# A change to a kernel

A Trainium2 kernel in raw Bass. Each change is traced through the code before it is run; then its result is given, and at the end why.

## The inputs

From the reference program:

~~~python
kernel_name = 'mk_prb_d4_jaxref_r8_775e81'
~~~

The reference program's inputs, by name, type and shape:

~~~text
L0_attn_inputs: float32 [16, 256, 128]
L0_attn_W_in: float32 [128, 512]
L0_attn_K_conv: float32 [4, 1, 256]
L0_attn_b_conv: float32 [256]
L0_attn_W_x: float32 [128, 96]
L0_attn_W_dt: float32 [64, 256]
L0_attn_b_dt: float32 [256]
L0_attn_A_log: float32 [256, 16]
L0_attn_D: float32 [256]
L0_attn_W_out: float32 [256, 128]
L0_attn_b_out: float32 [128]
L0_ffn_norm_weight: float32 [128]
L0_ffn_router_weight: float32 [16, 128]
L0_ffn_router_bias: float32 [16]
L0_ffn_fc1_weight: float32 [12, 512, 128]
L0_ffn_fc1_bias: float32 [12, 512]
L0_ffn_fc2_weight: float32 [12, 128, 512]
L0_ffn_fc2_bias: float32 [12, 128]
L0_ffn_constant_vectors: float32 [2, 128]
L1_attn_Wq: float32 [128, 128]
L1_attn_bq: float32 [128]
L1_attn_Wk: float32 [128, 128]
L1_attn_bk: float32 [128]
L1_attn_Wv: float32 [128, 128]
L1_attn_bv: float32 [128]
L1_attn_Wo: float32 [128, 128]
L1_attn_bo: float32 [128]
L1_ffn_w1: float32 [8, 352, 128]
L1_ffn_w2: float32 [8, 128, 352]
L1_ffn_w3: float32 [8, 352, 128]
L1_ffn_new_w1: float32 [1, 352, 128]
L1_ffn_new_w2: float32 [1, 128, 352]
L1_ffn_new_w3: float32 [1, 352, 128]
L1_ffn_gate_weight: float32 [8, 128]
L1_ffn_new_gate_weight: float32 [1, 128]
L1_ffn_gate_bias: float32 [1]
L2_attn_w_qkv: float32 [128, 384]
L2_attn_b_qkv: float32 [384]
L2_attn_a_q: float32 [8, 16]
L2_attn_b_q: float32 [16, 8]
L2_attn_a_v: float32 [8, 16]
L2_attn_b_v: float32 [16, 8]
L2_attn_w_proj: float32 [128, 128]
L2_attn_b_proj: float32 [128]
L2_ffn_ln_g: float32 [128]
L2_ffn_ln_b: float32 [128]
L2_ffn_attn_w: float32 [128, 128]
L2_ffn_attn_b: float32 [128]
L2_ffn_gate_w: float32 [128, 8]
L2_ffn_w1: float32 [8, 128, 512]
L2_ffn_b1: float32 [8, 512]
L2_ffn_w2: float32 [8, 512, 128]
L2_ffn_b2: float32 [8, 128]
L2_ffn_next_w: float32 [128, 128]
L2_ffn_next_b: float32 [128]
L3_attn_ln_g: float32 [128]
L3_attn_ln_b: float32 [128]
L3_attn_W_in: float32 [128, 640]
L3_attn_b_in: float32 [640]
L3_attn_W_out: float32 [256, 128]
L3_attn_b_out: float32 [128]
L3_attn_gamma_q: float32 [128]
L3_attn_beta_q: float32 [128]
L3_attn_gamma_k: float32 [128]
L3_attn_beta_k: float32 [128]
L3_ffn_wg: float32 [128, 8]
L3_ffn_w1: float32 [8, 128, 512]
L3_ffn_b1: float32 [8, 512]
L3_ffn_w2: float32 [8, 512, 128]
L3_ffn_b2: float32 [8, 128]
~~~

## The kernel

This version passes the check below. Parts that the changes do not touch are left out, as marked.

~~~python
from collections import namedtuple
from contextlib import ExitStack, contextmanager
import concourse.bass as bass
from concourse import mybir
F32 = mybir.dt.float32
BF16 = mybir.dt.bfloat16
I32 = mybir.dt.int32
ALU = mybir.AluOpType
ACT = mybir.ActivationFunctionType
AX_X = mybir.AxisListType.X
P = 128
D = 128
BATCH, T = 16, 256
N = BATCH * T
NT = N // P
QT = T // P
# ... lines 17 to 21 left out
EXP_CENTRE = 2e-6
DI, DS, DTR, TAPS = 256, 16, 64, 4
DC = DI // P
# ... lines 25 to 35 left out
    def __init__(self, eng, sem, base=0):
        self.eng, self.sem, self.base, self.n = eng, sem, base, 0
    def add(self, ins):
        self.n += 1
        ins.then_inc(self.sem, 1)
    def wait(self):
        self.eng.wait_ge(self.sem, self.base + self.n)
    def step(self, ins):
        self.add(ins)
        self.wait()
@contextmanager
def section(nc, title, *names):
    sems = [nc.alloc_semaphore(f"{title}_{n}") for n in names]
    with ExitStack() as ctx:
        def sb(name, shape, dt=F32):
            return ctx.enter_context(nc.sbuf_tensor(f"{title}_{name}", shape, dt))
        yield namedtuple("Section", names + ("sems", "sb"))(*sems, sems, sb)
    nc.clear_and_free_semaphores(sems)
    nc.all_engine_barrier()
def rows(ap):
    return ap.rearrange("p a b -> p (a b)")
# ... lines 57 to 59 left out
        def _(sp):
            sp.dma_start(g.x[:], t["x"].rearrange("(t p) d -> p t d", p=P)).then_inc(s.x_in, 16)
            sp.wait_ge(s.x_in, 16)
# ... lines 63 to 82 left out
def normalise(nc, g, title, src, dst, dst_t, kind, scale_col=None, bias_col=None, w_row=None):
    G = 4
    with section(nc, title, "cols_in", "stats_done", "aggr_done", "var_ready", "std_ready", "rstd_step", "xn_ready",
# ... lines 86 to 94 left out
        with nc.Block() as block:
            @block.sync
            def _(sp):
                nonlocal n_cols
                for c, col in enumerate((scale_col, bias_col)):
                    if col is not None:
                        sp.dma_start(cols[:, c:c + 1], col).then_inc(s.cols_in, 16)
                        n_cols += 16
                if w_row is not None:
                    sp.dma_start(wr[:], w_row.to_broadcast([P, D])).then_inc(s.cols_in, 16)
                    n_cols += 16
# ... lines 106 to 138 left out
            def _(pe):
                for i in range(NT):
                    pe.wait_ge(s.xn_ready, i + 1)
                    ins = nc.tensor.transpose(g.ps[:, i // G, (i % G) * P:(i % G + 1) * P], dst[:, i, :], g.ident[:])
                    if i % G == G - 1:
                        ins.then_inc(s.turned, 1)
            @block.scalar
            def _(act):
# ... lines 147 to 150 left out
                for b in range(NT // G):
                    act.wait_ge(s.turned, b + 1)
                    to = dst_t[:, b * G * P:(b + 1) * G * P]
                    if scale_col is not None:
                        nc.scalar.activation(to, g.ps[:, b, :], ACT.Identity, scale=cols[:, 0:1],
                                             bias=cols[:, 1:2]).then_inc(s.t_ready, 1)
                    else:
                        nc.scalar.copy(to, g.ps[:, b, :]).then_inc(s.t_ready, 1)
                act.wait_ge(s.t_ready, NT // G)
def mamba_in(nc, g, t, u, gate):
    XZ = 8
    with section(nc, "conv", "w_in", "xz_ready", "conv_step", "act_done") as s:
# ... lines 163 to 166 left out
        with nc.Block() as block:
            @block.sync
            def _(sp):
                for dst, src in ((w, "m_w_in"), (taps, "m_taps"), (bc, "m_b_conv")):
                    sp.dma_start(dst[:], t[src]).then_inc(s.w_in, 16)
# ... lines 172 to 188 left out
            def _(dve):
                dve.wait_ge(s.w_in, 48)
                dve.sem_inc(s.conv_step, 2 * XZ)
                def body(b, p):
# ... lines 193 to 195 left out
                    for k, shift in ((1, 0), (0, -1), (2, 1), (3, 2)):
# ... lines 197 to 207 left out
                        if shift != 2:
                            step.wait()
# ... lines 210 to 212 left out
            def _(act):
                act.wait_ge(s.w_in, 48)
                nc.scalar.preload_act_table(ACT.Silu)
                act.sem_inc(s.act_done, 2)
                def body(b, p):
                    act.wait_ge(s.xz_ready, b + 1)
                    nc.scalar.activation(gate[:, :, bass.ds(b * T, T)],
                                         g.ps[:, 2 * p + 1, :].rearrange("p (c t) -> p c t", c=DC), ACT.Silu)
                    act.wait_ge(s.conv_step, b * XZ + 3 * XZ)
                    for c in range(DC):
                        ins = nc.scalar.activation(u[:, c, bass.ds(b * T, T)], acc[:, p, c, :], ACT.Silu,
# ... lines 224 to 266 stand in the diff
                pool.wait_ge(s.sel_fill, 1)
                for q in range(3):
                    v = sel[2 * DS * q:2 * DS * (q + 1), :, :]
                    nc.gpsimd.affine_select(out=v, in_=v, compare_op=ALU.not_equal, fill=1.0, base=0,
# ... lines 271 to 407 stand in the diff
    with section(nc, title, "w_in", "zeroed", "iota_done", "logits_ready", "step", "shift_ready", "exp_ready",
                 "chosen_ready", "pos_ready", "rows_ready", "scattered") as s:
        W = s.sb("router", [P, E])
        bias = s.sb("bias", [P, E])
        rev = s.sb("rev", [P, E])
        lg = s.sb("lg", [P, NT, E])
        p = s.sb("p", [P, NT, E])
# ... lines 415 to 441 left out
        with nc.Block() as block:
            @block.sync
            def _(sp):
                sp.dma_start(W[:], t[router]).then_inc(s.w_in, 16)
                if title == "route0":
                    sp.dma_start(bias[:], t["f0_router_b"].to_broadcast([P, E])).then_inc(s.w_in, 16)
                if title == "route1":
                    sp.dma_start(bias[:], t["f1_gate_b"].to_broadcast([P, E])).then_inc(s.w_in, 16)
                rep = n_rows * D // P // 512
                sp.dma_start(disp.rearrange("(p r) d -> p (r d)", p=P).rearrange("p (r c) -> p r c", c=512),
                             g.zeros[:, None, :].to_broadcast([P, rep, 512])).then_inc(s.zeroed, 16)
            n_w = 32 if title in ("route0", "route1") else 16
            @block.tensor
            def _(pe):
# ... lines 456 to 461 left out
                ch = chosen[:].rearrange("p t e -> p (t e)")
                nc.tensor.matmul(g.ps[:, 1, 0:NT * E], g.before[:], ch, start=True, stop=True)
                nc.tensor.matmul(g.ps[:, 2, 0:NT * E], g.ones_b[:], ch, start=True, stop=True).then_inc(s.pos_ready, 1)
            @block.scalar
            def _(act):
                if title == "route0":
# ... lines 468 to 470 left out
                    nc.scalar.activation(val[:, 1, :], sm[:], ACT.Sigmoid, scale=-1.0).then_inc(s.exp_ready, 1)
# ... lines 472 to 476 left out
            def _(dve):
# ... lines 478 to 483 left out
                c.wait()
# ... lines 485 to 494 left out
                if title != "route0":
                    dve.sem_inc(s.shift_ready, 1)
# ... lines 497 to 590 left out
def experts(nc, g, t, title, packed, n_exp, cap, disp, ybuf, func):
    CT, HC = cap // P, cap // 2
    W2, B1, B2, WN = FC * P, 2 * FC * P, 2 * FC * P + FC, 2 * FC * P + FC + D
    H = 2 * FC
# ... lines 595 to 601 left out
        w_in, x_in, stored = (s.w_in0, s.w_in1), (s.x_in0, s.x_in1), (s.stored0, s.stored1)
        y_ps = g.ps[:, 6:8, :].rearrange("p k c -> p (k c)")[:, 0:CT * D].rearrange("p (t d) -> p t d", d=D)
        t_ps = g.ps[:, 4:6, :].rearrange("p k c -> p (k c)")[:, 0:cap]
        def each(eng, body):
            with eng.Fori(0, n_exp // 2 - 1) as it:
                for p in range(2):
                    body(it * 2 + p, it, p, False)
            body(n_exp - 2, n_exp // 2 - 1, 0, False)
            body(n_exp - 1, n_exp // 2 - 1, 1, True)
        with nc.Block() as block:
            @block.sync
            def _(sp):
                def body(e, it, p, last):
                    sp.wait_ge(s.turned, e + 1)
                    sp.dma_start(xin[:, p], disp[bass.ds(e * cap, cap), :].rearrange("(t p) d -> p t d", p=P)
                                 ).then_inc(x_in[p], 16)
                    sp.wait_ge(s.y_out, e + 1)
                    sp.dma_start(w[:, p], t[packed][bass.ds(e, 1)].rearrange("a p n -> (a p) n")).then_inc(w_in[p], 16)
                each(sp, body)
# ... lines 621 to 677 left out
            def _(pool):
                def body(e, it, p, last):
                    pool.wait_ge(s.y_out, e + 3)
                    pool.dma_start(ybuf[bass.ds(e * cap, cap), :].rearrange("(t p) d -> p t d", p=P),
                                   yo[:, p]).then_inc(stored[p], 16)
                each(pool, body)
                for p in range(2):
                    pool.wait_ge(stored[p], n_exp // 2 * 16)
# ... lines 686 to 694 left out
            def _(sp):
                if xr is not None:
                    sp.dma_start(cv[:], t["f0_const"].to_broadcast([P, 2, D])).then_inc(s.cv_in, 16)
            @block.gpsimd
            def _(pool):
                for i in range(NT):
                    for k in range(top):
                        pool.indirect_dma_start(gb[:, k, i, :], None, ybuf,
                                                bass.IndirectOffsetOnAxis(ap=r.rows_i[:, k, i:i + 1], axis=0),
                                                bounds_check=ybuf.shape[0] - 1,
                                                oob_is_err=False).then_inc(gathered[i // GRP], 16)
# ... lines 706 to 725 left out
def grouped(nc, g, t, disp, ybuf, r):
    NJ = TILES1
    with section(nc, "grouped", "w_in", "x_in0", "x_in1", "turned", "xt_ready", "ab_ready", "a_ready", "h_ready",
# ... lines 729 to 738 left out
        def each(eng, body):
            with eng.Fori(0, NJ // 2 - 1) as it:
                for p in range(2):
                    body(it * 2 + p, it, p, False)
            body(NJ - 2, NJ // 2 - 1, 0, False)
            body(NJ - 1, NJ // 2 - 1, 1, True)
        with nc.Block() as block:
            @block.sync
            def _(sp):
                sp.dma_start(w13[:], t["f1_w13"]).then_inc(s.w_in, 16)
                sp.dma_start(w2[:], t["f1_w2"]).then_inc(s.w_in, 16)
                def body(j, it, p, last):
                    sp.wait_ge(s.turned, j + 1)
                    sp.dma_start(xin[:, p, :], disp[bass.ds(j * P, P), :]).then_inc(x_in[p], 16)
                each(sp, body)
            @block.tensor
            def _(pe):
# ... lines 756 to 771 left out
                def body(j, it, p, last):
# ... lines 773 to 788 left out
                    ins.then_inc(s.y_ready, 1)
# ... lines 790 to 793 left out
            def _(act):
                nc.scalar.preload_act_table(ACT.Silu)
                act.sem_inc(s.ht_ready, 2)
                def body(j, it, p, last):
# ... lines 798 to 804 left out
                    nc.scalar.copy(ht[0:n, p, 2, :], g.ps[0:n, 4 * p + 3, 2 * P:3 * P]).then_inc(s.ht_ready, 1)
                each(act, body)
            @block.vector
            def _(dve):
                dve.sem_inc(s.y_out, 2)
                dve.sem_inc(s.h_ready, 2)
# ... lines 811 to 813 left out
                def body(j, it, p, last):
# ... lines 815 to 820 left out
                    dve.wait_ge(s.y_ready, j + 1)
# ... lines 822 to 826 left out
            def _(pool):
                def body(j, it, p, last):
                    pool.wait_ge(s.y_out, j + 3)
                    pool.dma_start(ybuf[bass.ds(j * P, P), :], yo[:, p, :]).then_inc(stored[p], 16)
                each(pool, body)
                for p in range(2):
                    pool.wait_ge(stored[p], NJ // 2 * 16)
# ... lines 834 to 859 left out
def moe3(nc, g, t):
    with ExitStack() as c:
        r = Names()
        r.rows_i = c.enter_context(nc.sbuf_tensor("rows3", [P, 1, NT], I32))
        r.w = c.enter_context(nc.sbuf_tensor("w3", [P, 1, NT], F32))
        disp = nc.dram_tensor("disp3", (E3 * CAP3, D), F32, kind="Internal").ap()
        ybuf = nc.dram_tensor("ybuf3", (E3 * CAP3, D), F32, kind="Internal").ap()
        route(nc, g, t, "route3", g.xn, g.xn_t, "f3_gate", E3, 1, CAP3, 0, disp, r)
# ... lines 868 to 870 left out
def project_parts(nc, g, t, title, wq, bq, wk, bk, q_parts, k_parts):
    CH = 512
    NCH = N // CH
    with section(nc, title, "w_in", "mm_ready", "y_done", "high_done", "rem_done", "mid_done", "low_done", "stored0",
                 "stored1") as s:
        w = s.sb("w", [P, 2, D])
        b = s.sb("b", [P, 2])
        y = s.sb("y", [P, 2, 2, CH])
# ... lines 879 to 891 stand in the diff
                for i, (wn, bn) in enumerate(((wq, bq), (wk, bk))):
                    sp.dma_start(w[:, i, :], wn).then_inc(s.w_in, 16)
                    sp.dma_start(b[:, i:i + 1], bn).then_inc(s.w_in, 16)
                with sp.Fori(0, NCH // 2) as it:
                    for p in range(2):
                        at = sp.snap((it * 2 + p) * CH)
                        sp.wait_ge(s.low_done, it * 2 + p + 1)
                        for m, out in ((0, q_parts), (1, k_parts)):
                            sp.dma_start(out[:, :, bass.ds(at, CH)].rearrange("a r t -> r a t"),
                                         parts[:, p, :, m]).then_inc(stored[p], 16)
                for p in range(2):
                    sp.wait_ge(stored[p], NCH // 2 * 32)
            @block.tensor
            def _(pe):
                pe.wait_ge(s.w_in, 64)
                pe.sem_inc(s.y_done, 2)
                def stage(ch, turn, p, now, prev):
                    if now:
                        pe.wait_ge(s.y_done, ch + 1)
                        for m in range(2):
# ... lines 912 to 918 stand in the diff
                def stage(ch, turn, p, now, prev):
                    if now:
                        dve.wait_ge(s.mm_ready, ch + 1)
                        for m in range(2):
                            ins = nc.vector.tensor_scalar(y[:, p, m, :], g.ps[:, 2 * p + m, :], b[:, m:m + 1], None,
                                                          ALU.add)
                        ins.then_inc(s.y_done, 1)
                    if prev:
                        dve.wait_ge(s.mid_done, ch)
                        nc.vector.tensor_tensor(parts[:, 1 - p, 2], rem[:, 1 - p], parts[:, 1 - p, 1],
                                                ALU.subtract).then_inc(s.low_done, 1)
                    if now:
# ... lines 931 to 937 stand in the diff
                    if now:
                        if not isinstance(turn, int):
                            act.wait_ge(stored[p], turn * 32)
                        act.wait_ge(s.y_done, ch + 3)
# ... lines 942 to 948 stand in the diff
    QH = P // 4
    NG = H // 4
    RING = 4
    AHEAD = 2
    FIRST_MAX = 5
    with section(nc, title, "w_in", "filled", "consts", "qk_in00", "qk_in01", "qk_in10", "qk_in11",
                 "xb_ready", "v_ready", "vx_ready",
# ... lines 956 to 958 left out
        wo_s = s.sb("wo", [P, NG, D])
# ... lines 960 to 964 left out
        vx = s.sb("vx", [P, 2, QT, H, QH])
# ... lines 966 to 978 left out
        def each(eng, stage):
# ... lines 980 to 992 left out
        with nc.Block() as block:
            @block.sync
            def _(sp):
                for dst, src in ((wv_s, wv), (wo_s, wo), (bv_s, bv), (bo_s, bo)):
                    sp.dma_start(dst[:], src).then_inc(s.w_in, 16)
# ... lines 998 to 1011 left out
                with sp.Fori(0, HALF - 1) as it:
                    for p in range(2):
                        at = sp.snap((it * 2 + p + 2) * T)
# ... lines 1015 to 1030 left out
            def _(pe):
                pe.wait_ge(s.w_in, 64)
                pe.wait_ge(s.consts, 2)
                pe.sem_inc(s.pv_done, RING)
# ... lines 1035 to 1061 left out
                def values(b, p, h):
                    gi, r = h // 4, h % 4
# ... lines 1064 to 1076 left out
                def stage(b, loads, p, now, ahead, prev):
# ... lines 1078 to 1221 left out
            def _(sp):
                for dst, src in ((a, t[m + "_a"]), (bb, t[m + "_b"]), (eye, t[m + "_eye"]), (w, wt), (bi, b)):
                    sp.dma_start(dst[:], src).then_inc(s.in_done, 16)
# ... lines 1225 to 1259 left out
def ffn2(nc, g, t):
    MB, RUN, H = 2, N // 2 // E2, FC
    C = MB * RUN
    W2, B1, B2, WN = FC * P, 2 * FC * P, 2 * FC * P + FC, 2 * FC * P + FC + 1
    with ExitStack() as ctx:
# ... lines 1265 to 1267 left out
        with section(nc, "mlp2", "c_in", "w_in0", "w_in1", "a_ready", "xa_ready", "h_ready", "act_done", "y_ready",
# ... lines 1269 to 1281 left out
            def each(eng, body):
                with eng.Fori(0, E2 // 2 - 1) as it:
                    for p in range(2):
                        body(it * 2 + p, it, p, False)
                body(E2 - 2, E2 // 2 - 1, 0, False)
                body(E2 - 1, E2 // 2 - 1, 1, True)
            with nc.Block() as block:
                @block.sync
                def _(sp):
                    for dst, src in ((aw, "f2_aw"), (nw, "f2_nw"), (ab, "f2_ab"), (nb, "f2_nb")):
                        sp.dma_start(dst[:], t[src]).then_inc(s.c_in, 16)
                    def body(e, it, p, last):
                        sp.wait_ge(s.yt_ready, e + 1)
                        sp.dma_start(w[:, p], t["f2_packed"][bass.ds(e, 1)].rearrange("a p n -> (a p) n")
                                     ).then_inc(w_in[p], 16)
                    each(sp, body)
# ... lines 1298 to 1329 left out
                def _(act):
                    nc.scalar.preload_act_table(ACT.Gelu)
                    def body(e, it, p, last):
                        act.wait_ge(s.y_ready, e)
                        for f in range(FC):
                            act.wait_ge(s.h_ready, e * H + f + 1)
                            nc.scalar.activation(ht[:, f, :], g.ps[:, 1 + f, 0:C], ACT.Gelu,
                                                 bias=w[:, p, B1 + f:B1 + f + 1]).then_inc(s.act_done, 1)
# ... lines 1338 to 1343 left out
                def _(dve):
# ... lines 1345 to 1352 left out
                    def body(e, it, p, last):
# ... lines 1354 to 1360 left out
                        xs = g.x[:].rearrange("p (m t) d -> p m (t d)", m=MB)[:, :, bass.ds(e * RUN, RUN)]
# ... lines 1362 to 1365 left out
def attn3(nc, g, t):
    EC = EG // P
    with ExitStack() as ctx:
# ... lines 1369 to 1371 left out
        with section(nc, "gau", "w_in", "xb_ready", "p_ready", "act_done", "qk_ready", "s_ready", "relu_done",
                     "a_ready", "o_ready", "g_ready", "f_ready", "x_step") as s:
            w = s.sb("w", [P, 2 * EG + D])
            bu = s.sb("bu", [P, EC])
# ... lines 1376 to 1387 left out
            at = s.sb("at", [P, QT, T])
            gt = s.sb("gt", [P, EC, T])
            def each(eng, stage):
                stage(0, 1, False, True)
                with eng.Fori(0, BATCH // 2 - 1) as it:
                    for p in range(2):
                        stage(it * 2 + p, p, True, True)
                stage(BATCH - 2, 0, True, True)
                stage(BATCH - 1, 1, True, False)
            with nc.Block() as block:
                @block.sync
                def _(sp):
                    for dst, src in ((w, "a3_w"), (bu, "a3_bu"), (bz, "a3_bz"), (bv, "a3_bv"), (qk, "a3_qk"),
                                     (wo, "a3_wo"), (bo, "a3_bo")):
                        sp.dma_start(dst[:], t[src]).then_inc(s.w_in, 16)
                @block.gpsimd
                def _(pool):
                    def stage(b, p, now, ahead):
                        if ahead:
                            nb = b + 1 if now else b
                            pool.wait_ge(s.p_ready, nb)
                            nc.gpsimd.tensor_copy(xb[:], x3_t[:, bass.ds(nb * T, T)]).then_inc(s.xb_ready, 1)
                    each(pool, stage)
                @block.tensor
                def _(pe):
                    pe.wait_ge(s.w_in, 112)
                    def stage(b, p, now, ahead):
# ... lines 1415 to 1435 left out
                        if now:
# ... lines 1437 to 1443 left out
                            ins.then_inc(s.o_ready, 1)
# ... lines 1445 to 1455 left out
                def _(act):
                    act.wait_ge(s.w_in, 112)
                    nc.scalar.preload_act_table(ACT.Silu)
                    def stage(b, p, now, ahead):
                        if ahead:
# ... lines 1461 to 1466 left out
                            for c in range(EC):
                                nc.scalar.activation(ut[:, np_, c, :], g.ps[:, 0, c * T:(c + 1) * T], ACT.Silu,
                                                     bias=bu[:, c:c + 1])
# ... lines 1470 to 1473 left out
                def _(dve):
                    dve.wait_ge(s.w_in, 112)
                    vv = nc.vector
                    def stage(b, p, now, ahead):
                        nb, np_ = (b + 1, 1 - p) if now else (b, 0)
                        if now:
# ... lines 1480 to 1483 left out
                            dve.wait_ge(s.o_ready, b)
                            vv.tensor_tensor(at[:], rl[:], rl[:], ALU.mult).then_inc(s.a_ready, 1)
# ... lines 1486 to 1490 left out
                        if now:
                            dve.wait_ge(s.o_ready, b + 1)
# ... lines 1493 to 1496 left out
                            xs = g.x[:, bass.ds(b * QT, QT), :]
                            vv.tensor_tensor(xs, xs, g.ps[:, 5, 0:QT * D].rearrange("p (k d) -> p k d", k=QT),
                                             ALU.add).then_inc(s.x_step, 1)
                            dve.wait_ge(s.x_step, b * 2 + 1)
                            vv.tensor_tensor(xs, xs, g.xn[:, bass.ds(b * QT, QT), :], ALU.add).then_inc(s.x_step, 1)
                    each(dve, stage)
def mamba(nc, g, t):
# ... lines 1504 to 1511 stand in the diff
        def _(sp):
            sp.dma_start(out.rearrange("(t p) d -> p t d", p=P), g.x[:]).then_inc(s.stored, 16)
            sp.wait_ge(s.stored, 16)
def program(nc, t, out, parts=None):
    with ExitStack() as ctx:
        def sb(name, shape, dt=F32):
            return ctx.enter_context(nc.sbuf_tensor(name, shape, dt))
        g = Names()
        g.ps = ctx.enter_context(nc.psum_tensor("banks", [P, 8, 512], F32))
        g.x = sb("x_tok", [P, NT, D])
        g.xn = sb("xn_tok", [P, NT, D])
        g.xn_t = sb("xn_t", [P, N])
        g.ident = sb("ident", [P, P])
        g.ident_b = sb("ident_b", [P, P], BF16)
        g.ones_b = sb("ones_b", [P, P], BF16)
        g.before = sb("before", [P, P], BF16)
# ... lines 1528 to 1533 left out
        for layer, blocks in enumerate(((mamba, moe0), (attn1, moe1), (attn2, ffn2), (attn3, moe3))):
            wanted = [f for f, kind in zip(blocks, "af") if parts is None or f"{layer}{kind}" in parts]
            if wanted:
                normalise(nc, g, f"norm{layer}", g.x, g.xn, g.xn_t, "ln")
# ... lines 1538 to 1540 left out
def layouts(i):
    import numpy as np
    def c(a):
        return np.ascontiguousarray(a)
    def cols(a):
        return c(np.asarray(a).reshape(-1, P).T)
    o = {"x": c(np.asarray(i["L0_attn_inputs"]).reshape(N, D))}
    w_x = np.asarray(i["L0_attn_W_x"])
# ... lines 1549 to 1557 stand in the diff
    o["m_w_out"] = c(np.asarray(i["L0_attn_W_out"]).reshape(DC, P, D).transpose(1, 0, 2))
    o["m_b_out"] = c(np.asarray(i["L0_attn_b_out"])[None, :])
    def pack(w1, b1, w2, b2):
        w1, b1, w2, b2 = (np.asarray(a) for a in (w1, b1, w2, b2))
        e, _, f = w1.shape
        return c(np.concatenate([
            w1, w2.reshape(e, f // P, P, D).transpose(0, 2, 1, 3).reshape(e, P, -1),
            b1.reshape(e, f // P, P).transpose(0, 2, 1), np.broadcast_to(b2[:, None, :], (e, P, D))], axis=2))
    o["f0_norm"] = c(np.asarray(i["L0_ffn_norm_weight"])[None, :])
    o["f0_router"] = c(np.asarray(i["L0_ffn_router_weight"]).T)
    o["f0_router_b"] = c(np.asarray(i["L0_ffn_router_bias"])[None, :])
    o["f0_const"] = c(np.asarray(i["L0_ffn_constant_vectors"])[None])
    o["f0_packed"] = pack(np.asarray(i["L0_ffn_fc1_weight"]).transpose(0, 2, 1), i["L0_ffn_fc1_bias"],
                          np.asarray(i["L0_ffn_fc2_weight"]).transpose(0, 2, 1), i["L0_ffn_fc2_bias"])
    w1, w2, w3, gate = (np.concatenate([np.asarray(i["L1_ffn_" + k]), np.asarray(i["L1_ffn_new_" + k])])
                        for k in ("w1", "w2", "w3", "gate_weight"))
    o["f1_gate"] = c(gate.T)
    o["f1_gate_b"] = c(np.concatenate([np.zeros(E1 - 1, np.float32), np.asarray(i["L1_ffn_gate_bias"])])[None, :])
# ... lines 1576 to 1609 left out
    w_in, b_in = np.asarray(i["L3_attn_W_in"]), np.asarray(i["L3_attn_b_in"])
# ... lines 1611 to 1632 left out
~~~

## The check

Each version is built for the chip and then run in the instruction-level simulator with its race detector on. The run must end, and the outputs must be finite and agree with the reference within bounds. A version can fail by a data race, a semaphore race, a deadlock, NaN or inf, wrong values, a read of memory that it has not written, or a refusal by the build. The simulator fills memory that was never written with NaN and refuses most reads of bytes that still belong to an earlier tile. The race detector takes semaphore waits and drains, with what follows from them, as order. Queue order serves between TensorE's matmuls and transposes, except in the row-tile case below; on another engine it does not order a compute instruction's write after an earlier compute instruction's read, whatever the distance. It also counts as data races, when nothing orders them, two engines on one PSUM bank and 32-partition quadrant, reads included; two matmuls from different row tiles of one tiling mode into one bank and quadrant; and two Pool instructions in which different Q7 cores both read or both write the same 16 partitions, the cores being counted from each operand's start partition. A wait on an engine's compute instruction covers its earlier compute instructions. Most reads of SBUF or PSUM bytes last written under another tensor's name are refused, padding included.

## Change 1, to the kernel above

~~~diff
--- before.py
+++ after.py
@@ -224,43 +224,144 @@
                                                    bias=bc[:, c:c + 1])
                     ins.then_inc(s.act_done, 1)
                 batches(act, body)
-def mamba_scan(nc, g, t, u, gate):
+def in_turn(eng, n, stage):
+    stage(0, 0, 0, True, False)
+    stage(1, 0, 1, True, True)
+    with eng.Fori(1, n // 2) as it:
+        for p in range(2):
+            stage(it * 2 + p, it, p, True, True)
+    stage(n, 0, 0, False, True)
+def mamba_delta(nc, g, t, delta, bc3):
+    CH = 512
+    NCH = N // CH
+    KBC = 3 * 2 * DS
+    W = 2 * DS
+    with section(nc, "delta", "w_in", "dt_ready", "dtx_done", "z_ready", "zb_done", "high_done", "rem_done",
+                 "copied", "split_done", "abs_done", "exp_done", "ln_done", "delta_done") as s:
+        w_dt_in = s.sb("w_dt_in", [P, P])
+        w_bc = s.sb("w_bc", [P, KBC])
+        w_dt = s.sb("w_dt", [P, DI])
+        b_dt = s.sb("b_dt", [P, DC])
+        dtx = s.sb("dtx", [P, 2, CH])
+        rem = s.sb("rem", [KBC, 2, CH])
+        e = s.sb("e", [P, DC, N])
+        with nc.Block() as block:
+            @block.sync
+            def _(sp):
+                for dst, src in ((w_dt_in, "m_w_dt_in"), (w_bc, "m_w_bc"), (w_dt, "m_w_dt"), (b_dt, "m_b_dt")):
+                    sp.dma_start(dst[:], t[src]).then_inc(s.w_in, 16)
+            @block.tensor
+            def _(pe):
+                pe.wait_ge(s.w_in, 64)
+                pe.sem_inc(s.rem_done, 2)
+                pe.sem_inc(s.zb_done, 2)
+                def stage(ch, turn, p, now, prev):
+                    if now:
+                        x = g.xn_t[:, bass.ds(ch * CH, CH)]
+                        pe.wait_ge(s.rem_done, ch + 1)
+                        nc.tensor.matmul(g.ps[:, 4 * p, :], w_dt_in[:], x, start=True, stop=True)
+                        nc.tensor.matmul(g.ps[0:KBC, 4 * p + 1, :], w_bc[:], x, start=True,
+                                         stop=True).then_inc(s.dt_ready, 1)
+                    if prev:
+                        q = 1 - p
+                        pe.wait_ge(s.dtx_done, ch)
+                        pe.wait_ge(s.zb_done, ch)
+                        for c in range(DC):
+                            ins = nc.tensor.matmul(g.ps[:, 4 * q + 2 + c, :], w_dt[:, c * P:(c + 1) * P], dtx[:, q],
+                                                   start=True, stop=True)
+                        ins.then_inc(s.z_ready, 1)
+                in_turn(pe, NCH, stage)
+            @block.vector
+            def _(dve):
+                dve.wait_ge(s.w_in, 64)
+                dve.sem_inc(s.split_done, 1)
+                def stage(ch, turn, p, now, prev):
+                    q = 1 - p
+                    if now:
+                        dve.wait_ge(s.dt_ready, ch + 1)
+                        nc.vector.tensor_copy(dtx[:, p], g.ps[:, 4 * p, :]).then_inc(s.dtx_done, 1)
+                    if prev:
+                        dve.wait_ge(s.z_ready, ch)
+                        for c in range(DC):
+                            ins = nc.vector.tensor_scalar(delta[:, c, bass.ds((ch - 1) * CH, CH)],
+                                                          g.ps[:, 4 * q + 2 + c, :], b_dt[:, c:c + 1], None, ALU.add)
+                        ins.then_inc(s.zb_done, 1)
+                    if now:
+                        if prev:
+                            dve.wait_ge(s.split_done, ch)
+                        dve.wait_ge(s.high_done, ch + 1)
+                        nc.vector.tensor_tensor(rem[:, p], g.ps[0:KBC, 4 * p + 1, :], bc3[:, bass.ds(ch * CH, CH)],
+                                                ALU.subtract).then_inc(s.rem_done, 1)
+                    if prev:
+                        dve.wait_ge(s.copied, ch)
+                        low = bc3[2 * W:3 * W, bass.ds((ch - 1) * CH, CH)]
+                        nc.vector.tensor_tensor(low, rem[2 * W:3 * W, q], low, ALU.subtract).then_inc(s.split_done, 1)
+                in_turn(dve, NCH, stage)
+                with dve.Fori(0, NCH) as ch:
+                    dve.wait_ge(s.ln_done, ch + 1)
+                    d = delta[:, :, bass.ds(ch * CH, CH)]
+                    nc.vector.scalar_tensor_tensor(out=d, in0=d, scalar=0.0, in1=e[:, :, bass.ds(ch * CH, CH)],
+                                                   op0=ALU.max, op1=ALU.add).then_inc(s.delta_done, 1)
+            @block.scalar
+            def _(act):
+                nc.scalar.preload_act_table(ACT.Exp)
+                def stage(ch, turn, p, now, prev):
+                    if now:
+                        act.wait_ge(s.dt_ready, ch + 1)
+                        to = bass.ds(ch * CH, CH)
+                        nc.scalar.copy(bc3[:, to], g.ps[0:KBC, 4 * p + 1, :]).then_inc(s.high_done, 1)
+                    if prev:
+                        act.wait_ge(s.zb_done, ch + 2)
+                        at = bass.ds((ch - 1) * CH, CH)
+                        nc.scalar.activation(e[:, :, at], delta[:, :, at], ACT.Abs).then_inc(s.abs_done, 1)
+                    if now:
+                        act.wait_ge(s.rem_done, ch + 3)
+                        nc.scalar.copy(bc3[W:2 * W, to], rem[W:2 * W, p])
+                        nc.scalar.copy(bc3[2 * W:3 * W, to], rem[2 * W:3 * W, p]).then_inc(s.copied, 1)
+                    if prev:
+                        act.wait_ge(s.abs_done, ch)
+                        nc.scalar.activation(e[:, :, at], e[:, :, at], ACT.Exp, scale=-1.0).then_inc(s.exp_done, 1)
+                in_turn(act, NCH, stage)
+                act.wait_ge(s.exp_done, NCH)
+                nc.scalar.preload_act_table(ACT.Ln)
+                with act.Fori(0, NCH) as ch:
+                    at = bass.ds(ch * CH, CH)
+                    nc.scalar.activation(e[:, :, at], e[:, :, at], ACT.Ln, bias=1.0).then_inc(s.ln_done, 1)
+def mamba_scan(nc, g, t, u, gate, delta, bc3):
     NG, GN = 4, DS // 4
     KBC = 3 * 2 * DS
-    with section(nc, "scan", "w_in", "sel_fill", "sel_done", "neg_a", "dtbc_ready", "dtx_ready", "bc_step", "z_ready",
-                 "act_step", "zr_step", "b_ready", "c_ready", "bu_used", "da_ready", "scan_step", "hc_ready",
-                 "y_ready", "yg_ready", "o_ready", "x_done", "z_free", "hc_free") as s:
-        w_dt_in = s.sb("w_dt_in", [P, DTR])
-        w_bc = s.sb("w_bc", [P, KBC])
-        w_dt = s.sb("w_dt", [DTR, DI])
-        b_dt = s.sb("b_dt", [P, DC])
+    with section(nc, "scan", "w_in", "sel_fill", "sel_done", "neg_a", "b_ready", "c_ready", "bu_used", "da_ready",
+                 "scan_step", "hc_ready", "y_ready", "yg_ready", "o_ready", "x_done", "du_ready") as s:
         a_neg = s.sb("a_neg", [P, DC, DS])
         d_col = s.sb("d_col", [P, DC])
+        d_diag = s.sb("d_diag", [P, DC, P])
         w_out = s.sb("w_out_m", [P, DC, D])
         b_out = s.sb("b_out_m", [1, D])
         sel = s.sb("state_sel", [KBC, 2 * DS, P], BF16)
-        dtx = s.sb("dtx", [DTR, T])
-        bc3 = s.sb("bc3", [KBC, T], BF16)
-        rem = s.sb("bc_rem", [KBC, T])
-        zr = s.sb("zr", [P, DC, T])
-        e1 = s.sb("e1", [P, DC, T])
         exp_centre = s.sb("exp_centre", [P, 1])
-        delta = s.sb("delta", [P, DC, T])
-        du = s.sb("du", [P, DC, T])
-        da = s.sb("da", [P, 2, GN, T])
-        bu = s.sb("bu", [P, 2, GN, T])
-        h = s.sb("h", [P, 2, GN, T])
-        hc = s.sb("hc", [P, 2, GN, T])
+        du = s.sb("du", [P, 2, DC, T])
+        da = s.sb("da", [P, DC, GN, T])
+        bu = s.sb("bu", [P, GN, T])
+        h = s.sb("h", [P, GN, T])
+        hc = s.sb("hc", [P, DC, GN, T])
         yg = s.sb("yg", [P, DC, T])
         b_ps = g.ps[:, 0:2, :].rearrange("p k (n t) -> p (k n) t", t=T)
         c_ps = g.ps[:, 2:4, :].rearrange("p k (n t) -> p (k n) t", t=T)
+        W_IN = 4 * 16
+        READY = 6
+        def y_ps(p, c):
+            return g.ps[:, 4 + p, c * T:(c + 1) * T]
+        def each(eng, stage):
+            stage(0, 0, True, False)
+            with eng.Fori(0, BATCH // 2 - 1) as it:
+                for q in range(2):
+                    stage(it * 2 + 1 + q, (1 + q) % 2, False, False)
+            stage(BATCH - 1, 1, False, True)
         with nc.Block() as block:
             @block.sync
             def _(sp):
-                for dst, src in ((w_dt_in, "m_w_dt_in"), (w_bc, "m_w_bc"), (w_dt, "m_w_dt"), (b_dt, "m_b_dt"),
-                                 (a_neg, "m_a_log"), (d_col, "m_d"), (w_out, "m_w_out"), (b_out, "m_b_out")):
+                for dst, src in ((a_neg, "m_a_log"), (d_col, "m_d"), (w_out, "m_w_out"), (b_out, "m_b_out")):
                     sp.dma_start(dst[:], t[src]).then_inc(s.w_in, 16)
-            W_IN = 8 * 16
             @block.gpsimd
             def _(pool):
                 nc.gpsimd.memset(sel[:], 0.0).then_inc(s.sel_fill, 1)
@@ -271,137 +372,128 @@
                                             pattern=[[-1, 2 * DS], [0, P]],
                                             channel_multiplier=1).then_inc(s.sel_done, 1)
                     pool.wait_ge(s.sel_done, q + 1)
-                nc.gpsimd.memset(exp_centre[:], EXP_CENTRE); nc.gpsimd.memset(da[:, :, :, 0:1], 0.0).then_inc(s.sel_done, 1)
+                nc.gpsimd.memset(da[:, :, :, 0:1], 0.0).then_inc(s.sel_done, 1)
+                nc.gpsimd.memset(exp_centre[:], EXP_CENTRE).then_inc(s.sel_done, 1)
+                def stage(b, p, first, last):
+                    if not first:
+                        pool.wait_ge(s.bu_used, b * 2 * NG - 2 * NG + 2)
+                    nc.gpsimd.tensor_tensor(du[:, p], delta[:, :, bass.ds(b * T, T)], u[:, :, bass.ds(b * T, T)],
+                                            ALU.mult).then_inc(s.du_ready, 1)
+                each(pool, stage)
             @block.tensor
             def _(pe):
                 pe.wait_ge(s.w_in, W_IN)
-                pe.wait_ge(s.sel_done, 4)
-                with pe.Fori(0, BATCH) as b:
-                    x = g.xn_t[:, bass.ds(b * T, T)]
-                    pe.wait_ge(s.z_free, b + 1)
-                    nc.tensor.matmul(g.ps[0:DTR, 6, 0:T], w_dt_in[:], x, start=True, stop=True)
-                    nc.tensor.matmul(g.ps[0:KBC, 6, T:2 * T], w_bc[:], x, start=True,
-                                     stop=True).then_inc(s.dtbc_ready, 1)
-                    pe.wait_ge(s.dtx_ready, b + 1)
-                    pe.wait_ge(s.x_done, b + 1)
-                    for c in range(DC):
-                        ins = nc.tensor.matmul(g.ps[:, 7, c * T:(c + 1) * T], w_dt[:, c * P:(c + 1) * P], dtx[:],
+                pe.wait_ge(s.sel_done, READY)
+                def spread_b(b, gi):
+                    for n in range(GN):
+                        ins = nc.tensor.matmul(b_ps[:, n, :], sel[:, gi * GN + n, :], bc3[:, bass.ds(b * T, T)],
                                                start=True, stop=True)
-                    ins.then_inc(s.z_ready, 1)
-                    pe.wait_ge(s.bc_step, b * 5 + 5)
-                    for gi in range(NG + 1):
-                        if gi < NG:
-                            pe.wait_ge(s.bu_used, b * 2 * NG + 2 * gi + 2)
-                            for n in range(GN):
-                                ins = nc.tensor.matmul(b_ps[:, n, :], sel[:, gi * GN + n, :], bc3[:],
-                                                       start=True, stop=True)
-                            ins.then_inc(s.b_ready, 1)
-                        if gi > 0:
-                            for c in range(DC):
-                                pe.wait_ge(s.hc_ready, b * 2 * NG + 2 * (gi - 1) + c + 1 + 2)
-                                for n in range(GN):
-                                    ins = nc.tensor.matmul(g.ps[:, 4 + c, 0:T], g.ident[:], hc[:, c, n, :],
-                                                           start=(gi == 1 and n == 0), stop=(gi == NG and n == GN - 1))
-                                ins.then_inc(s.y_ready, 1)
-                        if gi < NG:
-                            pe.wait_ge(s.hc_ready, b * 2 * NG + 2 * gi + 2)
-                            for n in range(GN):
-                                ins = nc.tensor.matmul(c_ps[:, n, :], sel[:, DS + gi * GN + n, :], bc3[:],
-                                                       start=True, stop=True)
-                            ins.then_inc(s.c_ready, 1)
-                    pe.wait_ge(s.yg_ready, (b + 1) * DC)
+                    ins.then_inc(s.b_ready, 1)
+                def sum_states(b, p, gi, c):
+                    if gi == 0:
+                        nc.tensor.matmul(y_ps(p, c), d_diag[:, c, :], u[:, c, bass.ds(b * T, T)], start=True,
+                                         stop=False)
+                    for n in range(GN):
+                        ins = nc.tensor.matmul(y_ps(p, c), g.ident[:], hc[:, c, n, :], start=False,
+                                               stop=(gi == NG - 1 and n == GN - 1))
+                    ins.then_inc(s.y_ready, 1)
+                def project(b):
+                    pe.wait_ge(s.yg_ready, b)
+                    pe.wait_ge(s.x_done, b)
                     for k in range(QT):
                         o = g.ps[:, 7, k * D:(k + 1) * D]
                         for c in range(DC):
                             nc.tensor.matmul(o, yg[:, c, k * P:(k + 1) * P], w_out[:, c, :], start=(c == 0), stop=False)
                         ins = nc.tensor.matmul(o, g.ones_row[:], b_out[:], start=False, stop=True)
                     ins.then_inc(s.o_ready, 1)
+                def stage(b, p, first, last):
+                    for gi in range(NG):
+                        k = b * NG + gi
+                        pe.wait_ge(s.hc_ready, k * 2 + 2)
+                        for n in range(GN):
+                            ins = nc.tensor.matmul(c_ps[:, n, :], sel[:, DS + gi * GN + n, :],
+                                                   bc3[:, bass.ds(b * T, T)], start=True, stop=True)
+                        ins.then_inc(s.c_ready, 1)
+                        if gi > 0:
+                            sum_states(b, p, gi - 1, 1)
+                        elif not first:
+                            sum_states(b - 1, 1 - p, NG - 1, 1)
+                        if not (last and gi == NG - 1):
+                            pe.wait_ge(s.bu_used, k * 2 + 4)
+                            if gi < NG - 1:
+                                spread_b(b, gi + 1)
+                            else:
+                                spread_b(b + 1, 0)
+                        pe.wait_ge(s.hc_ready, k * 2 + 3)
+                        sum_states(b, p, gi, 0)
+                        if gi == 1 and not first:
+                            project(b)
+                spread_b(0, 0)
+                each(pe, stage)
+                pe.wait_ge(s.hc_ready, BATCH * NG * 2 + 2)
+                sum_states(BATCH - 1, 1, NG - 1, 1)
+                project(BATCH)
             @block.scalar
             def _(act):
                 act.wait_ge(s.w_in, W_IN)
                 nc.scalar.preload_act_table(ACT.Exp)
                 nc.scalar.activation(a_neg[:], a_neg[:], ACT.Exp).then_inc(s.neg_a, 1)
                 act.wait_ge(s.neg_a, 2)
-                act.wait_ge(s.sel_done, 4)
-                with act.Fori(0, BATCH) as b:
-                    act.wait_ge(s.zr_step, b * 4 + 2)
-                    step = Chain(act, s.act_step, b * 3)
-                    step.step(nc.scalar.activation(e1[:], zr[:], ACT.Abs))
-                    step.step(nc.scalar.activation(e1[:], e1[:], ACT.Exp, scale=-1.0))
-                    step.add(nc.scalar.activation(e1[:], e1[:], ACT.Ln, bias=1.0))
-                    act.wait_ge(s.zr_step, b * 4 + 3)
+                act.wait_ge(s.sel_done, READY)
+                def stage(b, p, first, last):
                     for gi in range(NG):
                         for c in range(DC):
                             act.wait_ge(s.scan_step, b * 2 * NG + 2 * gi + c + 1)
                             for n in range(GN):
-                                ins = nc.scalar.activation(da[:, c, n, 1:T], delta[:, c, 1:T], ACT.Exp,
-                                                           scale=a_neg[:, c, gi * GN + n:gi * GN + n + 1], bias=exp_centre[:])
+                                ins = nc.scalar.activation(da[:, c, n, 1:T], delta[:, c, bass.ds(b * T + 1, T - 1)],
+                                                           ACT.Exp, scale=a_neg[:, c, gi * GN + n:gi * GN + n + 1],
+                                                           bias=exp_centre[:])
                             ins.then_inc(s.da_ready, 1)
+                each(act, stage)
             @block.vector
             def _(dve):
                 dve.wait_ge(s.w_in, W_IN)
+                for c in range(DC):
+                    ins = nc.vector.tensor_scalar(d_diag[:, c, :], g.ident[:], d_col[:, c:c + 1], None, ALU.mult)
+                ins.then_inc(s.sel_done, 1)
                 dve.wait_ge(s.neg_a, 1)
                 nc.vector.tensor_scalar(a_neg[:], a_neg[:], -1.0, None, ALU.mult).then_inc(s.neg_a, 1)
-                for sem, n in ((s.x_done, 1), (s.bu_used, 2), (s.hc_ready, 2), (s.scan_step, 2), (s.z_free, 1),
-                               (s.hc_free, 2)):
+                for sem, n in ((s.x_done, 1), (s.bu_used, 2), (s.hc_ready, 2), (s.scan_step, 2), (s.y_ready, 2)):
                     dve.sem_inc(sem, n)
-                with dve.Fori(0, BATCH) as b:
-                    dve.wait_ge(s.dtbc_ready, b + 1)
-                    dve.wait_ge(s.c_ready, b * NG)
-                    nc.vector.tensor_copy(dtx[:], g.ps[0:DTR, 6, 0:T]).then_inc(s.dtx_ready, 1)
-                    raw = g.ps[0:KBC, 6, T:2 * T]
-                    step = Chain(dve, s.bc_step, b * 5)
-                    W = 2 * DS
-                    step.step(nc.vector.tensor_copy(bc3[:], raw))
-                    step.step(nc.vector.tensor_tensor(rem[:], raw, bc3[:], ALU.subtract))
-                    step.step(nc.vector.tensor_copy(bc3[W:2 * W, :], rem[W:2 * W, :]))
-                    step.step(nc.vector.tensor_copy(bc3[2 * W:3 * W, :], rem[2 * W:3 * W, :]))
-                    step.step(nc.vector.tensor_tensor(bc3[2 * W:3 * W, :], rem[2 * W:3 * W, :], bc3[2 * W:3 * W, :],
-                                                      ALU.subtract))
-                    dve.wait_ge(s.z_ready, b + 1)
-                    zs = Chain(dve, s.zr_step, b * 4)
-                    for c in range(DC):
-                        zs.add(nc.vector.tensor_scalar(zr[:, c, :], g.ps[:, 7, c * T:(c + 1) * T], b_dt[:, c:c + 1],
-                                                       None, ALU.add))
-                    zs.wait()
-                    dve.wait_ge(s.act_step, b * 3 + 3)
-                    zs.step(nc.vector.scalar_tensor_tensor(out=delta[:], in0=zr[:], scalar=0.0, in1=e1[:],
-                                                           op0=ALU.max, op1=ALU.add))
-                    zs.step(nc.vector.tensor_tensor(du[:], delta[:], u[:, :, bass.ds(b * T, T)], ALU.mult))
-                    dve.sem_inc(s.z_free, 1)
+                def gated(b, p):
+                    dve.wait_ge(s.y_ready, b * 2 * NG + 2)
+                    nc.vector.tensor_tensor(yg[:], g.ps[:, 4 + p, :].rearrange("p (c t) -> p c t", c=DC),
+                                            gate[:, :, bass.ds((b - 1) * T, T)], ALU.mult).then_inc(s.yg_ready, 1)
+                def add(b):
+                    dve.wait_ge(s.o_ready, b)
+                    xs = g.x[:, bass.ds((b - 1) * QT, QT), :]
+                    nc.vector.tensor_tensor(xs, xs, g.ps[:, 7, 0:QT * D].rearrange("p (k d) -> p k d", k=QT),
+                                            ALU.add).then_inc(s.x_done, 1)
+                def stage(b, p, first, last):
+                    dve.wait_ge(s.du_ready, b + 1)
                     for gi in range(NG):
                         for c in range(DC):
                             k = b * 2 * NG + 2 * gi + c + 1
                             if c == 0:
                                 dve.wait_ge(s.b_ready, b * NG + gi + 1)
-                            nc.vector.tensor_tensor(bu[:, c, :, :], b_ps,
-                                                    du[:, c:c + 1, :].to_broadcast([P, GN, T]),
+                            nc.vector.tensor_tensor(bu[:], b_ps, du[:, p, c:c + 1, :].to_broadcast([P, GN, T]),
                                                     ALU.mult).then_inc(s.bu_used, 1)
                             dve.wait_ge(s.bu_used, k + 2)
                             dve.wait_ge(s.da_ready, k)
-                            nc.vector.tensor_tensor_scan(h[:, c].rearrange("p n t -> p (n t)"),
-                                                         da[:, c].rearrange("p n t -> p (n t)"),
-                                                         bu[:, c].rearrange("p n t -> p (n t)"), 0.0,
+                            nc.vector.tensor_tensor_scan(rows(h[:]), rows(da[:, c]), rows(bu[:]), 0.0,
                                                          ALU.mult, ALU.add).then_inc(s.scan_step, 1)
                             dve.wait_ge(s.scan_step, k + 2)
                             if c == 0:
                                 dve.wait_ge(s.c_ready, b * NG + gi + 1)
-                            dve.wait_ge(s.y_ready, b * 2 * NG + 2 * gi + c if gi else b * 2 * NG)
-                            nc.vector.tensor_tensor(hc[:, c, :, :], h[:, c, :, :], c_ps,
-                                                    ALU.mult).then_inc(s.hc_ready, 1)
-                    for c in range(DC):
-                        dve.wait_ge(s.y_ready, b * 2 * NG + 2 * (NG - 1) + c + 1)
-                        nc.vector.scalar_tensor_tensor(out=zr[:, c, :], in0=u[:, c, bass.ds(b * T, T)],
-                                                       scalar=d_col[:, c:c + 1], in1=g.ps[:, 4 + c, 0:T],
-                                                       op0=ALU.mult, op1=ALU.add).then_inc(s.hc_free, 1)
-                    dve.wait_ge(s.hc_free, b * 2 + 4)
-                    for c in range(DC):
-                        nc.vector.tensor_tensor(yg[:, c, :], zr[:, c, :], gate[:, c, bass.ds(b * T, T)],
-                                                ALU.mult).then_inc(s.yg_ready, 1)
-                    dve.wait_ge(s.o_ready, b + 1)
-                    xs = g.x[:, bass.ds(b * QT, QT), :]
-                    nc.vector.tensor_tensor(xs, xs, g.ps[:, 7, 0:QT * D].rearrange("p (k d) -> p k d", k=QT),
-                                            ALU.add).then_inc(s.x_done, 1)
+                            dve.wait_ge(s.y_ready, k)
+                            nc.vector.tensor_tensor(hc[:, c, :, :], h[:], c_ps, ALU.mult).then_inc(s.hc_ready, 1)
+                        if gi == 0 and not first:
+                            gated(b, 1 - p)
+                        if gi == 1 and not first:
+                            add(b)
+                each(dve, stage)
+                gated(BATCH, 1)
+                add(BATCH)
 def route(nc, g, t, title, src, src_t, router, n_exp, top, cap, first, disp, r):
     E, K = n_exp, top
     n_rows = disp.shape[0]
@@ -879,13 +971,6 @@
         rem = s.sb("rem", [P, 2, 2, CH])
         parts = s.sb("parts", [P, 2, 3, 2, CH], BF16)
         stored = (s.stored0, s.stored1)
-        def each(eng, stage):
-            stage(0, 0, 0, True, False)
-            stage(1, 0, 1, True, True)
-            with eng.Fori(1, NCH // 2) as it:
-                for p in range(2):
-                    stage(it * 2 + p, it, p, True, True)
-            stage(NCH, 0, 0, False, True)
         with nc.Block() as block:
             @block.sync
             def _(sp):
@@ -912,7 +997,7 @@
                             ins = nc.tensor.matmul(g.ps[:, 2 * p + m, :], w[:, m, :], g.xn_t[:, bass.ds(ch * CH, CH)],
                                                    start=True, stop=True)
                         ins.then_inc(s.mm_ready, 1)
-                each(pe, stage)
+                in_turn(pe, NCH, stage)
             @block.vector
             def _(dve):
                 dve.wait_ge(s.w_in, 64)
@@ -931,7 +1016,7 @@
                         dve.wait_ge(s.high_done, ch + 1)
                         nc.vector.tensor_tensor(rem[:, p], y[:, p], parts[:, p, 0], ALU.subtract
                                                 ).then_inc(s.rem_done, 1)
-                each(dve, stage)
+                in_turn(dve, NCH, stage)
             @block.scalar
             def _(act):
                 def stage(ch, turn, p, now, prev):
@@ -942,7 +1027,7 @@
                         nc.scalar.copy(parts[:, p, 0], y[:, p]).then_inc(s.high_done, 1)
                         act.wait_ge(s.rem_done, ch + 1)
                         nc.scalar.copy(parts[:, p, 1], rem[:, p]).then_inc(s.mid_done, 1)
-                each(act, stage)
+                in_turn(act, NCH, stage)
 def attention(nc, g, title, wv, bv, wo, bo, q_parts, k_parts, causal, scale, pool_job=None):
     NB = 3 if causal else 4
     H = HEADS
@@ -1504,8 +1589,11 @@
     with ExitStack() as c:
         u = c.enter_context(nc.sbuf_tensor("u", [P, DC, N], F32))
         gate = c.enter_context(nc.sbuf_tensor("gate", [P, DC, N], F32))
+        delta = c.enter_context(nc.sbuf_tensor("delta", [P, DC, N], F32))
+        bc3 = c.enter_context(nc.sbuf_tensor("bc3", [3 * 2 * DS, N], BF16))
         mamba_in(nc, g, t, u, gate)
-        mamba_scan(nc, g, t, u, gate)
+        mamba_delta(nc, g, t, delta, bc3)
+        mamba_scan(nc, g, t, u, gate, delta, bc3)
 def store(nc, g, out):
     with section(nc, "store", "stored") as s, nc.Block() as block:
         @block.sync
@@ -1549,9 +1637,9 @@
     o["m_w_in"] = c(i["L0_attn_W_in"])
     o["m_taps"] = c(np.asarray(i["L0_attn_K_conv"])[:, 0, :].reshape(TAPS, DC, P).transpose(2, 1, 0))
     o["m_b_conv"] = cols(i["L0_attn_b_conv"])
-    o["m_w_dt_in"] = c(w_x[:, :DTR])
+    o["m_w_dt_in"] = c(np.pad(w_x[:, :DTR], ((0, 0), (0, P - DTR))))
     o["m_w_bc"] = c(np.concatenate([w_x[:, DTR:]] * 3, axis=1))
-    o["m_w_dt"] = c(i["L0_attn_W_dt"])
+    o["m_w_dt"] = c(np.pad(np.asarray(i["L0_attn_W_dt"]), ((0, P - DTR), (0, 0))))
     o["m_b_dt"] = cols(i["L0_attn_b_dt"])
     o["m_a_log"] = c(np.asarray(i["L0_attn_A_log"]).reshape(DC, P, DS).transpose(1, 0, 2))
     o["m_d"] = cols(i["L0_attn_D"])
~~~

### Trace

1. The hunks in order:
   - `in_turn` replaces the local `each` of `project_parts`.
   - `mamba_delta` is new. It uses PSUM banks 0-7 by parity, SBUF `dtx`, `rem` and `e`, and 13 semaphores, and it writes `delta` and `bc3`.
   - `mamba_scan` loses its delta part. `du` is double by parity, `bu` and `h` are single, `d_diag` is new, and `y_ps` is bank 4+p with both c halves. `sel_done` now counts to `READY = 6`.
   - Pool computes `du`, and PE, ACT and DVE use staged loops.
   - `project_parts` calls `in_turn`.
   - `mamba` allocates `delta` and `bc3`.
   - `layouts` pads `m_w_dt_in` and `m_w_dt` to 128.

2. `in_turn`, n = NCH = 8: stages 0 and 1, then it=1..3 gives ch 2..7, then stage 8 with p=0. Parity p equals ch % 2 throughout. `project_parts` has the same trips as its removed `each`, since its NCH is also 8.

3. Delta, PE against its readers. Is a bank rewritten too early?
   - `pe.wait_ge(s.rem_done, ch + 1)` with the initial 2: ch=2 needs 3, which is the `rem` subtraction of chunk 0.
   - That subtraction waited `high_done`, so ACT's read of bank 4p+1 is over, and the DVE `dtx` copy is an earlier DVE instruction.
   - Banks 4q+2 and 4q+3: stage 3 waits `zb_done` ≥ 3, which is the add of chunk 0. At ch=7 the value 7 covers chunk 4.
   - PE's `sem_inc` precedes every `dt_ready`, and the DVE increments follow from that. ACT's `rem_done` ≥ ch+3 and `zb_done` ≥ ch+2 therefore have one meaning each.

4. Delta, SBUF reuse.
   - `dtx[:, p]` at ch=2 is rewritten after DVE waited `z_ready` ≥ 1 in stage 1, which is PE's read of chunk 0.
   - `rem[:, 0]` at ch=2: `split_done` ≥ 2 covers the low subtraction of chunk 0, which itself waited `copied` ≥ 1.
   - `bc3[W:2 * W]` is overwritten only after `rem_done` ≥ ch+3, so DVE's read of the high part has ended.
   - `e` goes through Abs, Exp after `abs_done`, Ln after `exp_done` ≥ 8, then DVE after `ln_done`. At stage 8 `to` is unused.
   - Partition starts match: 32 with 32 and 64 with 64.
   - The padded weights give K=128, and `dtx` is written on all 128 partitions.

5. Delta, progress. Stage ch on ACT needs DVE's `zb_done` of the same stage. That needs `z_ready`, which needs `dtx_done` of stage ch-1. DVE's `copied` ≥ ch needs ACT stage ch-1 only. No cycle arises.

6. Space. x, xn and xn_t take 48 KiB, and u, gate and delta 96 KiB. `bc3` takes 8 KiB, the delta section about 42 KiB, and the scan section about 41 KiB. That is about 194 KiB plus small constants, some of them left out, against about 208 KiB usable. A full total cannot be formed.

7. Scan, DVE loop at k = b*8 + 2gi + c + 1.
   - `bu` is rewritten after `scan_step` ≥ k+2 of the previous trip.
   - `h` is read by the `hc` product of k-1. The next scan follows `bu_used` ≥ k+2, and that `bu` product was issued after the `hc` product, so it is covered.
   - `hc[:, c]`: `y_ready` ≥ k with the initial 2 means the sum of k-2 has finished.
   - `da[:, c]`: ACT waits `scan_step` ≥ k, which is scan k-2.
   - `du[:, p]`: at b=2 Pool waits `bu_used` ≥ 10, so batch 0 is all consumed.

8. Scan, PSUM waits. `c_ps` waits `hc_ready` ≥ 2k+2, covering both products of the prior group. `b_ps` waits `bu_used` ≥ 2k+4, covering both products of this one. `gated` reads bank 4+(1-p) while PE writes bank 4+p. Bank 7 waits `x_done` ≥ b, which is 1 at b=1 from the initial increment. The orders hold.

9. `sel_done` and its increments. Pool: three `affine_select`, then the memsets of `da` and `exp_centre`, 5 in all. DVE adds one: `ins.then_inc(s.sel_done, 1)` after `d_diag`. The total is 6, so `wait_ge(s.sel_done, READY)` on PE and ACT needs all of them. What of the intermediate waits, `pool.wait_ge(s.sel_done, q + 1)` with q=0,1,2?
   - Before the change only Pool incremented this semaphore, so value 1 meant the first select.
   - DVE's increment depends only on `dve.wait_ge(s.w_in, W_IN)` and on `g.ident`. Nothing orders it with Pool's selects, and Pool does not wait on `w_in`.
   - For q=0 the wait for 1 can be met by select 0 or by `d_diag`. For q=2 the wait for 3 can be met by three selects or by two and `d_diag`.
   - `d_diag` needs four small DMAs and two [128,128] products. Pool first fills `sel`, 32*128 = 4096 elements per partition, then selects over as many. The DVE increment may well land inside the selects.

   These are waits that different increments can meet, with no later line tying DVE's increment to either side. That the three selects write disjoint partitions does not change what each wait may be met by.

10. The accumulation groups. Previously y for c used bank 4+c. Now `y_ps(p, c)` is `g.ps[:, 4 + p, c * T:(c + 1) * T]`, so both c share one 2 KiB bank. At b=0, p=0 the PE order is:
    - gi=0: `sum_states(0,0,0,0)`: the `d_diag` matmul with `start=True` on columns 0-255, then four adds.
    - gi=1: `sum_states(0,0,0,1)`: `start=True` on columns 256-511 of the same bank.
    - gi=1: `sum_states(0,0,1,0)`: `start=False` on columns 0-255.

    The Trainium skill's PSUM page says a first matmul clears the written-bits of the whole bank over the quadrants it touches. The second start therefore clears the bits of columns 0-255 while that group is open. The next matmul there overwrites, and the D*u term and the states of gi=0 are lost for c=0 in every batch. The values stay finite and wrong.

11. Remaining places. `exp_centre` and `da[..., 0:1]` are written before `sel_done` reaches 6. `d_diag` is written by DVE before PE's wait ends. `y_ready` gets 2 from DVE before any `hc_ready` that PE's sums need, so those increments are ordered. `add(b)` at gi=1 needs `project(b)`, which PE issues after `hc_ready` of gi=1, c=0. DVE has already produced that, so there is no cycle.

12. Weighing. Two faults stand: the shared `sel_done` increment, met at the start of the scan, and the cleared written-bits, certain but visible only when outputs are compared. The detector would meet the unordered increment during the run, ahead of the comparison. The forecast is a semaphore race on `sel_done`, with wrong values as the alternative should the detector not report that wait.

Verdict before the run: it fails with a semaphore race (chance of passing: 3 in 100).

### Result

The version failed with a semaphore race.

~~~text
SemaphoreRace: Pool (I-938) waits for semaphore $102 scan_sel_done >= 1, which can be met by DVE (I-1727) (incremented it to 1) and also by Pool (I-932) (incremented it to 2): on hardware the wait may pass after either.
~~~

## Trying a fix

Step 9 found it: $102 is `sel_done`, and Pool's first select (I-932) or DVE's `d_diag` (I-1727) can meet Pool's wait for 1 (I-938). DVE needs its own semaphore, `diag_done`, awaited by PE. Step 10's second start also needs mending.

~~~diff
--- before.py
+++ after.py
@@ -332,5 +332,6 @@
     KBC = 3 * 2 * DS
     with section(nc, "scan", "w_in", "sel_fill", "sel_done", "neg_a", "b_ready", "c_ready", "bu_used", "da_ready",
-                 "scan_step", "hc_ready", "y_ready", "yg_ready", "o_ready", "x_done", "du_ready") as s:
+                 "scan_step", "hc_ready", "y_ready", "yg_ready", "o_ready", "x_done", "du_ready",
+                 "diag_done") as s:
         a_neg = s.sb("a_neg", [P, DC, DS])
         d_col = s.sb("d_col", [P, DC])
@@ -349,5 +350,5 @@
         c_ps = g.ps[:, 2:4, :].rearrange("p k (n t) -> p (k n) t", t=T)
         W_IN = 4 * 16
-        READY = 6
+        READY = 5
         def y_ps(p, c):
             return g.ps[:, 4 + p, c * T:(c + 1) * T]
@@ -385,4 +386,5 @@
                 pe.wait_ge(s.w_in, W_IN)
                 pe.wait_ge(s.sel_done, READY)
+                pe.wait_ge(s.diag_done, 1)
                 def spread_b(b, gi):
                     for n in range(GN):
@@ -392,5 +394,5 @@
                 def sum_states(b, p, gi, c):
                     if gi == 0:
-                        nc.tensor.matmul(y_ps(p, c), d_diag[:, c, :], u[:, c, bass.ds(b * T, T)], start=True,
+                        nc.tensor.matmul(y_ps(p, c), d_diag[:, c, :], u[:, c, bass.ds(b * T, T)], start=(c == 0),
                                          stop=False)
                     for n in range(GN):
@@ -456,5 +458,5 @@
                 for c in range(DC):
                     ins = nc.vector.tensor_scalar(d_diag[:, c, :], g.ident[:], d_col[:, c:c + 1], None, ALU.mult)
-                ins.then_inc(s.sel_done, 1)
+                ins.then_inc(s.diag_done, 1)
                 dve.wait_ge(s.neg_a, 1)
                 nc.vector.tensor_scalar(a_neg[:], a_neg[:], -1.0, None, ALU.mult).then_inc(s.neg_a, 1)
~~~

Only Pool now raises `sel_done`, five times, and PE waits separately for both `d_diag` products. In each y bank the c=0 `d_diag` matmul clears all written-bits before c=1 begins; c=1 without a start then overwrites its clear columns, and neither half is cleared midway. One semaphore is added while `scan` still uses fewer than before. The remaining risk is a later count or value fault that the early stop hid. Chance of passing: 86 in 100.

The patched version stopped with an error in the simulator.

~~~text
RuntimeError: I-1103: start=False matmul into banks outside an open accumulation group in that PSUM bank (none started, already stopped, or the data belongs to another group): missing start=True?
~~~

### A second try, on top of the first

The run shows the first fault gone and the first try's mend for step 10 falling short. I-1103 is a `start=False` matmul refused outside an open group. The new `start=(c == 0)` leaves the c=1 matmuls without a start of their own, and c=0's last sum in the bank, at gi=3, has `stop=True` before c=1's last sums are issued. With `start=True` the c=1 `d_diag` matmul would clear the c=0 bits again. A bank of its own for each open group avoids both. Banks 4, 5 and 6 suffice: c=0 alternates 4 and 5, because its next batch begins before `gated` reads the old sums; c=1 can take bank 6 alone. Its next batch begins at gi=1, while `gated` runs after gi=0, so PE must wait for `yg_ready` >= b there. `gated` then reads the halves separately.

~~~diff
--- before.py
+++ after.py
@@ -352,5 +352,5 @@
         READY = 5
         def y_ps(p, c):
-            return g.ps[:, 4 + p, c * T:(c + 1) * T]
+            return g.ps[:, 4 + p if c == 0 else 6, 0:T]
         def each(eng, stage):
             stage(0, 0, True, False)
@@ -394,5 +394,5 @@
                 def sum_states(b, p, gi, c):
                     if gi == 0:
-                        nc.tensor.matmul(y_ps(p, c), d_diag[:, c, :], u[:, c, bass.ds(b * T, T)], start=(c == 0),
+                        nc.tensor.matmul(y_ps(p, c), d_diag[:, c, :], u[:, c, bass.ds(b * T, T)], start=True,
                                          stop=False)
                     for n in range(GN):
@@ -418,4 +418,6 @@
                         ins.then_inc(s.c_ready, 1)
                         if gi > 0:
+                            if gi == 1 and not first:
+                                pe.wait_ge(s.yg_ready, b)
                             sum_states(b, p, gi - 1, 1)
                         elif not first:
@@ -465,6 +467,8 @@
                 def gated(b, p):
                     dve.wait_ge(s.y_ready, b * 2 * NG + 2)
-                    nc.vector.tensor_tensor(yg[:], g.ps[:, 4 + p, :].rearrange("p (c t) -> p c t", c=DC),
-                                            gate[:, :, bass.ds((b - 1) * T, T)], ALU.mult).then_inc(s.yg_ready, 1)
+                    for c in range(DC):
+                        ins = nc.vector.tensor_tensor(yg[:, c, :], y_ps(p, c), gate[:, c, bass.ds((b - 1) * T, T)],
+                                                      ALU.mult)
+                    ins.then_inc(s.yg_ready, 1)
                 def add(b):
                     dve.wait_ge(s.o_ready, b)
~~~

Every y group now starts in a bank with no other open group. The new PE wait closes no cycle: `gated` for batch b-1 needs its last sum, which PE issues at gi=0 of stage b, and DVE issues `gated` before gi=1. `yg_ready` still rises once per batch, on the second product, so `project` keeps its count. Bank 6 is otherwise unused in the scan. A value or space fault later in the program remains possible. Chance of passing: 88 in 100.

The patched version passed the check.

The run confirms that `diag_done` cures the race and that a bank per open group satisfies the simulator (not run on a chip). It does not show which matmul I-1103 was, nor test any hunk alone. Given up is the c=1 double buffering: from batch 1, PE must have `gated` finished before the first c=1 sum, where it previously waited only before `project`.

## Why change 1 failed

The deciding rule comes from the check's message: a wait that can be met by one engine's increment and also by another's, with nothing ordering the two, is a semaphore race. In the kernel before the change the same Pool waits stand, but only Pool incremented `sel_done`, and each wait ordered the next select's increment after it.

On a chip this ambiguity looks harmless by the code (not run) among the selects and for their readers: the selects write disjoint 32-partition blocks, `sel_fill` orders them after the memset, and PE and ACT wait for 6, which needs all six increments; the `da` memset that follows the third select is not covered by these reasons.

Step 10 found a second fault; no run reached it, for the first run stopped at the race and both tries changed those lines. By the Trainium skill's PSUM page, a start clears the written-bits of its whole bank over the quadrants it touches, so a group must not be opened by a start while another is open in that bank and quadrant. The same page allows one start for two groups in disjoint columns, if it is on the first matmul issued in that bank and quadrant, so by that page the first try's sums would be right on trn2 (not run). Leaving out the second start alone is still no way round it here: the simulator refuses a `start=False` matmul outside an open group, and c=0's last sum has `stop=True` before c=1's last sums. Before the change each c had its own bank, 4 + c.

The trace in hindsight. The forecast of the result was right, and step 9 decided it. Step 6 could not form a full total because some constants are left out; the patched version built and passed. The first run stopped before step 10's overwritten sums could show, and no run ended with wrong values. Step 12's claim that this fault is visible only when outputs are compared is not borne out: the simulator also checks for open accumulation groups, as the first try's message shows, and might have stopped there. The first try's mend of that step, one start for two groups in a bank, left c=0's stop ahead of c=1's last sums, and the simulator refused it; separate banks passed. Step 12 ranked first the fault that the run reported.

To carry over. When an engine is added as an incrementer of an existing semaphore, check every intermediate wait on it, not just the final total: here another engine's unordered increment could stand in for the select that Pool was counting. When two accumulation groups are moved into one bank and quadrant, check whether they are open at once: if so, a start of one must not fall between the matmuls of the other. Separate banks ensure that, and passed here.
